# A change to a kernel

A Trainium2 kernel in Tile for eight cores. Each change is traced through the code before it is run; then its result is given, and at the end why.

## The reference

~~~python
import numpy as np
import jax
import jax.numpy as jnp
def _softmax(x, axis=-1):
    return jax.nn.softmax(x, axis=axis)
def _gelu(x):
    return jax.nn.gelu(x, approximate=True)
def _silu(x):
    return jax.nn.silu(x)
def _sigmoid(x):
    return jax.nn.sigmoid(x)
def _layernorm(x, axis=-1, eps=1e-05):
    m = jnp.mean(x, axis=axis, keepdims=True)
    v = jnp.var(x, axis=axis, keepdims=True)
    return (x - m) / jnp.sqrt(v + eps)
def _scatter_add(tgt, idx, src, axis=0):
    return tgt.at[idx].add(src)
def _segment_sum(src, seg, n):
    return jax.ops.segment_sum(src, seg, n)
kernel_name = 'mk_prb_d1_jaxref_r4_4f3c0f'
def setup_float32(seed: int=0):
    np.random.seed(seed)
    _w = jnp.asarray
    def _L0_attn_setup():
        import jax, jax.numpy as jnp
        import numpy as np
        N_HEADS = 16
        MAX_DIST = 64
        key = jax.random.key(0)
        ks = jax.random.split(key, 7)
        B, S, D = (16, 128, 256)
        hd = D // N_HEADS
        num_rel = 2 * MAX_DIST + 1
        s = 0.02
        return {'x': jax.random.normal(ks[0], (B, S, D), dtype=jnp.float32), 'Wq': jax.random.normal(ks[1], (D, D), dtype=jnp.float32) * s, 'Wk': jax.random.normal(ks[2], (D, D), dtype=jnp.float32) * s, 'Wv': jax.random.normal(ks[3], (D, D), dtype=jnp.float32) * s, 'Eq': jax.random.normal(ks[4], (num_rel, hd), dtype=jnp.float32) * s, 'Ek': jax.random.normal(ks[5], (num_rel, hd), dtype=jnp.float32) * s, 'Ev': jax.random.normal(ks[6], (num_rel, hd), dtype=jnp.float32) * s}
    _L0_attn_in = _L0_attn_setup()
    def _L0_ffn_setup():
        import jax, jax.numpy as jnp
        import numpy as np
        NUM_EXPERTS = 8
        NUM_SELECTED = 2
        EXPERT_CAPACITY = 128
        NUM_GROUPS = 8
        def _routing(xg, w_router):
            G, T, H = xg.shape
            logits = jnp.einsum('gth,he->gte', xg, w_router)
            probs = jax.nn.softmax(logits, axis=-1)
            _gate, idx = jax.lax.top_k(probs, NUM_SELECTED)
            idx_kt = jnp.swapaxes(idx, 1, 2).reshape(G, -1)
            expert_mask = jax.nn.one_hot(idx_kt, NUM_EXPERTS, dtype=jnp.int32)
            priority = jnp.cumsum(expert_mask, axis=1) * expert_mask - 1
            priority = priority.reshape(G, NUM_SELECTED, T, NUM_EXPERTS)
            priority = jnp.swapaxes(priority, 1, 2).max(axis=2)
            dispatch = jax.nn.one_hot(priority, EXPERT_CAPACITY, dtype=xg.dtype)
            combine = probs[..., None] * dispatch
            return (dispatch, combine)
        key = jax.random.key(0)
        k1, k2, k3, k4 = jax.random.split(key, 4)
        B, S, H, F = (8, 512, 256, 1024)
        return {'x': jax.random.normal(k1, (B, S, H), jnp.float32), 'w_router': jax.random.normal(k2, (H, NUM_EXPERTS), jnp.float32) * 0.02, 'wi': jax.random.normal(k3, (NUM_EXPERTS, H, F), jnp.float32) * 0.02, 'wo': jax.random.normal(k4, (NUM_EXPERTS, F, H), jnp.float32) * 0.02}
    _L0_ffn_in = _L0_ffn_setup()
    _d = {'L0_attn_x': _L0_attn_in['x'], 'L0_attn_Wq': _L0_attn_in['Wq'], 'L0_attn_Wk': _L0_attn_in['Wk'], 'L0_attn_Wv': _L0_attn_in['Wv'], 'L0_attn_Eq': _L0_attn_in['Eq'], 'L0_attn_Ek': _L0_attn_in['Ek'], 'L0_attn_Ev': _L0_attn_in['Ev'], 'L0_ffn_w_router': _L0_ffn_in['w_router'], 'L0_ffn_wi': _L0_ffn_in['wi'], 'L0_ffn_wo': _L0_ffn_in['wo']}
    _x0 = _d['L0_attn_x']
    _d['L0_attn_x'] = jax.random.normal(jax.random.fold_in(jax.random.key(0), 1), (8, 1024, 256), dtype=_x0.dtype)
    del _x0
    return _d
def reference_float32(L0_attn_x, L0_attn_Wq, L0_attn_Wk, L0_attn_Wv, L0_attn_Eq, L0_attn_Ek, L0_attn_Ev, L0_ffn_w_router, L0_ffn_wi, L0_ffn_wo):
    def _L0_attn_ref(x, Wq, Wk, Wv, Eq, Ek, Ev):
        import jax, jax.numpy as jnp
        import numpy as np
        N_HEADS = 16
        MAX_DIST = 64
        B, S, D = x.shape
        H = N_HEADS
        hd = D // H
        r = jnp.arange(S)
        rel = jnp.clip(r[:, None] - r[None, :], -MAX_DIST, MAX_DIST) + MAX_DIST
        def proj(W):
            return jnp.einsum('bsd,de->bse', x, W).reshape(B, S, H, hd).transpose(0, 2, 1, 3)
        q, k, v = (proj(Wq), proj(Wk), proj(Wv))
        a_q = Eq[rel]
        a_k = Ek[rel]
        a_v = Ev[rel]
        content = jnp.einsum('bhld,bhmd->bhlm', q, k)
        rel_k = jnp.einsum('bhld,lmd->bhlm', q, a_k)
        rel_q = jnp.einsum('bhmd,lmd->bhlm', k, a_q)
        pos_pos = jnp.einsum('lmd,lmd->lm', a_q, a_k)
        scale = 1.0 / hd ** 0.5
        logits = (content + rel_k + rel_q + pos_pos) * scale
        attn = jax.nn.softmax(logits, axis=-1)
        out = jnp.einsum('bhlm,bhmd->bhld', attn, v) + jnp.einsum('bhlm,lmd->bhld', attn, a_v)
        return out.transpose(0, 2, 1, 3).reshape(B, S, D)
    def _L0_ffn_ref(x, w_router, wi, wo):
        import jax, jax.numpy as jnp
        import numpy as np
        NUM_EXPERTS = 8
        NUM_SELECTED = 2
        EXPERT_CAPACITY = 128
        NUM_GROUPS = 8
        def _routing(xg, w_router):
            G, T, H = xg.shape
            logits = jnp.einsum('gth,he->gte', xg, w_router)
            probs = jax.nn.softmax(logits, axis=-1)
            _gate, idx = jax.lax.top_k(probs, NUM_SELECTED)
            idx_kt = jnp.swapaxes(idx, 1, 2).reshape(G, -1)
            expert_mask = jax.nn.one_hot(idx_kt, NUM_EXPERTS, dtype=jnp.int32)
            priority = jnp.cumsum(expert_mask, axis=1) * expert_mask - 1
            priority = priority.reshape(G, NUM_SELECTED, T, NUM_EXPERTS)
            priority = jnp.swapaxes(priority, 1, 2).max(axis=2)
            dispatch = jax.nn.one_hot(priority, EXPERT_CAPACITY, dtype=xg.dtype)
            combine = probs[..., None] * dispatch
            return (dispatch, combine)
        B, S, H = x.shape
        T = B * S // NUM_GROUPS
        xg = x.reshape(NUM_GROUPS, T, H)
        dispatch, combine = _routing(xg, w_router)
        expert_in = jnp.einsum('gth,gtec->gech', xg, dispatch)
        h = jax.nn.gelu(jnp.einsum('gech,ehf->gecf', expert_in, wi))
        expert_out = jnp.einsum('gecf,efh->gech', h, wo)
        out = jnp.einsum('gech,gtec->gth', expert_out, combine)
        return out.reshape(B, S, H)
    x = L0_attn_x
    xn = _layernorm(x, axis=-1)
    x = x + _L0_attn_ref(xn, L0_attn_Wq, L0_attn_Wk, L0_attn_Wv, L0_attn_Eq, L0_attn_Ek, L0_attn_Ev) + _L0_ffn_ref(xn, L0_ffn_w_router, L0_ffn_wi, L0_ffn_wo)
    return x
_drawn_inputs = setup_float32
def setup_float32(seed=0):
    import zlib
    import numpy as np
    out = dict(_drawn_inputs(seed))
    spreads = {}
    factors = {'L0_attn_Wq': 8.0,
     'L0_attn_Wk': 8.0,
     'L0_attn_Wv': 5.299,
     'L0_attn_Eq': 8.0,
     'L0_attn_Ek': 8.0,
     'L0_attn_Ev': 3.396,
     'L0_ffn_w_router': 2.834,
     'L0_ffn_wi': 2.693}
    for name, (base, spread) in spreads.items():
        noise = np.random.default_rng([zlib.crc32(name.encode()), seed]).standard_normal(out[name].shape)
        drawn = base * np.exp(spread * noise) if base else spread * noise
        out[name] = jnp.asarray(drawn.astype(out[name].dtype))
    for name, factor in factors.items():
        out[name] = (out[name] * factor).astype(out[name].dtype)
    return out
def setup_inputs():
    return {k: jnp.asarray(v).astype(jnp.bfloat16) for k, v in setup_float32(0).items()}
def reference(**inputs):
    out = reference_float32(**{k: v.astype(jnp.float32) for k, v in inputs.items()})
    return jax.tree.map(lambda v: v.astype(jnp.bfloat16), out)
~~~

## The kernel

This version passes the check below. Parts that the changes do not touch are left out, as marked.

~~~python
import concourse.bass as bass
from concourse import mybir
# ... lines 3 to 8 stand in the diff
RW = 32 * 192 + 64
def input_shard_spec():
    return {"L0_attn_x": (("core_a", "core_b", "hbm"), None, None)}
def kernel(tc, ins, outs):
    from contextlib import ExitStack
    nc = tc.nc
    V, S, G, PE = nc.vector, nc.scalar, nc.gpsimd, nc.tensor
    x_d = ins["L0_attn_x"]
    out = outs[0]
    def mm(o, lhsT, rhs, start=True, stop=True):
# ... lines 19 to 24 stand in the diff
        base = es.enter_context(tc.sbuf_pool(name="base", bufs=1))
        lgp = es.enter_context(tc.psum_pool(name="lgp", bufs=2))
        pop = es.enter_context(tc.psum_pool(name="pop", bufs=1))
        msp = es.enter_context(tc.psum_pool(name="msp", bufs=3))
        def bank(name="mb"):
            return msp.tile([128, 512], F32, name=name, tag="mb")
        mo = ExitStack()
        mpool = mo.enter_context(tc.sbuf_pool(name="mpool", bufs=1, side="right"))
        eo_ = ExitStack()
        early = eo_.enter_context(tc.sbuf_pool(name="early", bufs=1, side="right"))
        xt = base.tile([128, 8, 256], BF, name="xt")
        xv = x_d[0].rearrange("(t p) d -> p t d", p=128)
        for c in range(4):
            nc.sync.dma_start(out=xt[:, 2 * c:2 * c + 2, :], in_=xv[:, 2 * c:2 * c + 2, :])
        Er, Eb = {}, {}
        for nm in ("q", "k", "v"):
            d = ins["L0_attn_E" + nm]
            Er[nm] = early.tile([128, 16], BF, name="Er" + nm)
            nc.scalar.dma_start(out=Er[nm][:], in_=d[0:128, :])
            Eb[nm] = early.tile([128, 2, 16], BF, name="Eb" + nm)
            nc.scalar.dma_start(out=Eb[nm][:, 0, :], in_=d[0:1, :].partition_broadcast(128))
            nc.scalar.dma_start(out=Eb[nm][:, 1, :], in_=d[128:129, :].partition_broadcast(128))
        Er1q = early.tile([128, 16], BF, name="Er1q")
        nc.scalar.dma_start(out=Er1q[:], in_=ins["L0_attn_Eq"][1:129, :])
        Wraw = {}
        for nm in ("q", "k", "v"):
            Wraw[nm] = early.tile([128, 2, 256], BF, name="W" + nm)
            nc.sync.dma_start(out=Wraw[nm][:], in_=ins["L0_attn_W" + nm][:, :].rearrange("(k p) e -> p k e", p=128))
        wr = early.tile([128, 2, 8], BF, name="wr")
        nc.sync.dma_start(out=wr[:], in_=ins["L0_ffn_w_router"][:, :].rearrange("(k p) e -> p k e", p=128))
        ident = base.tile([128, 128], BF, name="ident")
        identL = base.tile([128, 128], BF, name="identL")
        identR = base.tile([128, 128], BF, name="identR")
# ... lines 58 to 64 stand in the diff
                        base=0, channel_multiplier=1)
        G.affine_select(out=anti[:], in_=ones[:], pattern=[[1, 128]], compare_op=ALU.is_equal, fill=0.0,
                        base=-127, channel_multiplier=1)
        G.memset(mneg["q"][:], -1.0)
        G.memset(mneg["k"][:], -1.0)
        G.affine_select(out=mneg["q"][:], in_=mneg["q"][:], pattern=[[1, 128]], compare_op=ALU.is_ge, fill=0.0,
                        base=-127, channel_multiplier=1)
        G.affine_select(out=mneg["k"][0:64], in_=mneg["k"][0:64], pattern=[[1, 128]], compare_op=ALU.is_ge, fill=0.0,
                        base=-63, channel_multiplier=1)
        G.affine_select(out=mneg["k"][64:128], in_=mneg["k"][64:128], pattern=[[1, 128]], compare_op=ALU.is_ge,
# ... lines 75 to 81 stand in the diff
        V.tensor_copy(identR[64:128, 64:128], ident[64:128, 64:128])
        pidx = base.tile([128, 1], I32, name="pidx")
        pmod = base.tile([128, 1], I32, name="pmod")
        rowc = base.tile([128, 2], F32, name="rowc")
        G.iota(pidx[:], pattern=[[0, 1]], base=0, channel_multiplier=1)
        V.tensor_single_scalar(pmod[:], pidx[:], 31, op=ALU.bitwise_and)
        V.tensor_scalar(rowc[:, 0:1], pmod[:], 17.0, None, op0=ALU.is_equal)
        V.tensor_scalar(rowc[:, 1:2], pmod[:], 16.0, None, op0=ALU.is_equal)
        A = {nm: base.tile([128, 4, 1024], BF, name="A" + nm) for nm in ("q0", "q1", "k0", "k1")}
        Vt = [base.tile([128, 8, 288], BF, name=f"V{i}") for i in range(2)]
        EVT = base.tile([128, 256, 16], BF, name="EVT")
        EVC = base.tile([128, 64, 2, 16], BF, name="EVC")
        OT = base.tile([128, 4, 1024], BF, name="OT")
# ... lines 95 to 109 stand in the diff
            V.memset(s_[:, 64:].rearrange("p (n c) -> p n c", c=192)[:, :, 128:192], 0.0)
        for i in range(2):
            V.memset(Vt[i][:], 1.0)
        st = early.tile([128, 8, 6], F32, name="st")
        mv = early.tile([128, 8, 2], F32, name="mv")
        rstd = early.tile([128, 8], F32, name="rstd")
        nmr = early.tile([128, 8], F32, name="nmr")
        epst = early.tile([128, 1], F32, name="epst")
        V.memset(epst[:], 1e-5)
        for t in range(8):
            V.bn_stats(st[:, t, :], xt[:, t, :])
# ... lines 121 to 123 left out
        V.scalar_tensor_tensor(nmr[:], mv[:, :, 0], -1.0, rstd[:], op0=ALU.mult, op1=ALU.mult)
        xh = mpool.tile([128, 8, 256], BF, name="xh")
        xhT = early.tile([128, 2, 1024], BF, name="xhT")
        xlT = early.tile([128, 2, 1024], BF, name="xlT")
        Wp = {}
        for nm in ("q", "k"):
            Wp[nm] = early.tile([128, 2, 16, 32], BF, name="Wp" + nm)
            G.memset(Wp[nm][:], 0.0)
            for k in range(2):
                G.tensor_copy(Wp[nm][:, k, :, 0:16], Wraw[nm][:, k, :].rearrange("p (h d) -> p h d", d=16))
        Dd = {}
        for nm in ("q", "k", "v"):
            Dd[nm] = early.tile([128, 2, 16], BF, name="D" + nm)
            for i in range(2):
                V.tensor_tensor(Dd[nm][:, i, :], Er[nm][:], Eb[nm][:, i, :], op=ALU.subtract)
        Dq1 = early.tile([128, 16], BF, name="Dq1")
        V.tensor_tensor(Dq1[:], Er1q[:], Eb["q"][:, 0, :], op=ALU.subtract)
        ppt = early.tile([128, 2, 16], F32, name="ppt")
# ... lines 142 to 154 left out
        for n, (tab, mov) in enumerate(((TK, anti), (TQ, ident))):
            tp = bank("tp")
# ... lines 157 to 172 left out
        for hf in range(2):
            for k in range(2):
                tp = bank("tp")
# ... lines 176 to 179 left out
        def proj(g):
            for a, nm in enumerate(("k", "q")):
                b0 = 2 if nm == "k" else 0
                for hf in range(2):
                    pj = bank("pj")
                    for k in range(2):
                        mm(pj[:], Wp[nm][:, k, 4 * g:4 * g + 4, :], xhT[:, k, hf * 512:(hf + 1) * 512], k == 0, k == 1)
                    for i in range(2):
                        dst = A[nm + str(i)][:, g, hf * 512:(hf + 1) * 512]
                        bv = bvec[:, b0 + i:b0 + i + 1]
                        if i == 0:
                            S.activation(dst, pj[:], ACTF.Identity, bias=bv)
                        else:
                            V.tensor_scalar(dst, pj[:], bv, None, op0=ALU.add)
        proj(0)
        for t in range(8):
            pj = bank("pj")
            for k in range(2):
                mm(pj[:, 0:256], xhT[:, k, t * 128:(t + 1) * 128], Wraw["v"][:, k, :], k == 0, k == 1)
            for i in range(2):
                V.tensor_tensor(Vt[i][:, t, 0:272].rearrange("p (h d) -> p h d", d=17)[:, :, 0:16],
                                pj[:, 0:256].rearrange("p (h d) -> p h d", d=16),
                                Eb["v"][:, i:i + 1, :].to_broadcast([128, 16, 16]), op=ALU.add)
        def ev_tables():
            zt = early.tile([128, 16], BF, name="zt")
# ... lines 205 to 209 left out
            G.memset(EVC[:], 0.0)
            for i, sc in enumerate((scr0[:, :], scr1[:, :])):
                er = early.tile([128, 128, 16], BF, name="er")
                nc.sync.dma_start(out=er[:], in_=bass.AP(tensor=sc.tensor, offset=sc.offset + 16,
                                                         ap=[[16, 128], [16, 128], [1, 16]]))
                for c4 in range(4):
                    tp = bank("tp")
                    mm(tp[:], anti[:], er[:, c4 * 32:c4 * 32 + 32, :])
                    S.copy(EVT[:, i * 128 + c4 * 32:i * 128 + c4 * 32 + 32, :],
# ... lines 219 to 226 stand in the diff
                for tt in range(2):
                    t = t2 * 2 + tt
                    xf = early.tile([128, 256], F32, name="xf", bufs=2)
                    xl = early.tile([128, 256], BF, name="xl", bufs=2)
                    G.tensor_scalar(xf[:], xt[:, t, :], mv[:, t, 0:1], rstd[:, t:t + 1],
                                    op0=ALU.subtract, op1=ALU.mult)
                    G.tensor_tensor(xl[:], xf[:], xh[:, t, :], op=ALU.subtract)
                    for k in range(2):
                        mm(tp[:, k * 256 + tt * 128:k * 256 + (tt + 1) * 128], xl[:, k * 128:(k + 1) * 128], ident[:])
                V.tensor_copy(xlT[:, :, t2 * 256:(t2 + 1) * 256], tp[:].rearrange("p (k l) -> p k l", k=2))
            lgs = early.tile([128, 8, 8], F32, name="lgs")
            m8 = early.tile([128, 8, 8], F32, name="m8")
            rp = bank("rp")
            for t in range(8):
                for n, (src, k) in enumerate(((xhT, 0), (xhT, 1), (xlT, 0), (xlT, 1))):
                    mm(rp[:, t * 8:t * 8 + 8], src[:, k, t * 128:(t + 1) * 128], wr[:, k, :], n == 0, n == 3)
            V.tensor_copy(lgs[:], rp[:, 0:64].rearrange("p (t e) -> p t e", e=8))
            for t in range(8):
                V.max(m8[:, t, :], lgs[:, t, :])
            mk = early.tile([128, 2, 8, 8], BF, name="mk")
            for kk in range(2):
                V.tensor_tensor(mk[:, kk], lgs[:], m8[:, :, kk:kk + 1].to_broadcast([128, 8, 8]), op=ALU.is_equal)
            pr = early.tile([128, 8, 8], F32, name="pr")
            ssum = early.tile([128, 8], F32, name="ssum")
            V.tensor_tensor(pr[:], lgs[:], m8[:, :, 0:1].to_broadcast([128, 8, 8]), op=ALU.subtract)
# ... lines 252 to 268 stand in the diff
            nc.sync.dma_start(out=w[:], in_=ins["L0_ffn_wi"][e].rearrange("(k p) f -> p k f", p=128))
            wts["i", e] = w
        def load_wo(e):
            w = wpool.tile([128, 8, 256], BF, name="wo")
# ... lines 273 to 304 stand in the diff
                        for ff in range(4):
                            f = hf * 4 + ff
                            for k in range(2):
                                mm(hp[:, ff * 128:(ff + 1) * 128], wi[:, k, f * 128:(f + 1) * 128], ein[:, k, :],
# ... lines 309 to 329 stand in the diff
                for s in "qk":
                    src = A["k0"] if s == "q" else A["q0"]
                    tab = TQ if s == "q" else TK
                    for jp in range(2):
                        stg = stgs[stn[0] % 3]
                        stn[0] += 1
                        for th in range(2):
                            kb = [bank("kb") for _ in range(2)]
                            for tt in range(4):
                                T = th * 4 + tt
                                for jj in range(2):
                                    rows = slice(32 * (2 * jp + jj), 32 * (2 * jp + jj) + 32)
                                    mm(kb[jj][:, tt * 128:(tt + 1) * 128], src[rows, g, 128 * T:128 * T + 128], tab[rows, :])
                            for jj in range(2):
                                for tt in range(4):
                                    n = 64 + (jj * 8 + th * 4 + tt) * 192
                                    c = 127
                                    V.scalar_tensor_tensor(stg[:, n:n + 128], mneg[s][:],
                                                           kb[jj][:, tt * 128 + c:tt * 128 + c + 1],
                                                           kb[jj][:, tt * 128:tt * 128 + 128], op0=ALU.mult, op1=ALU.add)
                            yield
                        d = skw[g, s]
                        if jp == 0:
# ... lines 353 to 360 stand in the diff
            return bass.AP(tensor=a.tensor, offset=off, ap=[[RW - 1, 64], [8 * 192, nj], [192, nT], [1, n]])
        bsel = {}
        def load_b(hf, g):
            i = (hf * 4 + g) % NB
            bsel[hf, g] = (bqs[i], bks[i])
            for s, b in (("q", bqs[i]), ("k", bks[i])):
                d = skw[g, s]
                for h in range(2):
                    ps = slice(64 * h, 64 * h + 64)
                    nc.sync.dma_start(out=b[ps, :, 64 * h:64 * h + 768].rearrange("p j (t c) -> p j t c", c=192),
                                      in_=skew(d, 64 * h, 0, 4, 4 * hf, 4, 64 * h, 192))
                if s == "q" and hf == 0:
                    nc.sync.dma_start(out=b[0:64, :, 768:832], in_=skew(d, 0, 0, 4, 4, 1, 0, 64)[:, :, 0])
                if s == "q" and hf == 1:
                    nc.sync.dma_start(out=b[64:128, :, 0:64], in_=skew(d, 64, 0, 4, 3, 1, 192, 64)[:, :, 0])
        PW = {}
        def step(g, hf, T, po, first, last):
            lo = hf * 512
            dl = 128 * T
            Tl = T - 4 * hf
            P = pp_.tile([128, 4, 512], BF, name="P")
            bd = min(max(dl + 64, lo), lo + 512)
            pieces = [(i, a, b) for i, a, b in ((0, lo, bd), (1, bd, lo + 512)) if b > a]
            diag = 0 <= Tl < 4
            left = T > 0 and 1 <= Tl <= 4
            right = T < 7 and -1 <= Tl <= 2
            if diag or left or right:
                bq, bk = bsel[hf, g]
            for pair in range(2):
                lg = lgp.tile([128, 2, 512], F32, name="lg", tag="lg")
                js = [(jj, pair * 2 + jj) for jj in range(2)]
                for jj, j in js:
                    rows = slice(32 * j, 32 * j + 32)
                    for n, (i, a, b) in enumerate(pieces):
                        mm(lg[:, jj, a - lo:b - lo], A[f"k{i}"][rows, g, dl:dl + 128], A[f"q{i}"][rows, g, a:b], n == 0, False)
                for jj, j in js:
                    if diag:
                        o = lg[:, jj, dl - lo:dl - lo + 128]
                        mm(o, ident[:], bq[:, j, 192 * Tl + 64:192 * Tl + 192], False, False)
                        mm(o, bk[:, j, 192 * Tl + 64:192 * Tl + 192], ident[:], False, True)
                    if left:
                        mm(lg[:, jj, dl - 64 - lo:dl - lo], identL[:], bq[:, j, 192 * Tl:192 * Tl + 64], False, False)
                    if right:
                        mm(lg[:, jj, dl + 128 - lo:dl + 192 - lo], identR[:], bq[:, j, 192 * Tl + 192:192 * Tl + 256], False, False)
                for jj, j in js:
                    if left:
                        mm(lg[0:64, jj, dl - 64 - lo:dl - lo], bk[:, j, 192 * Tl:192 * Tl + 64], ident[:, 64:128], False, True)
                    if right:
                        mm(lg[64:128, jj, dl + 128 - lo:dl + 192 - lo], bk[:, j, 192 * Tl + 192:192 * Tl + 256],
# ... lines 410 to 435 stand in the diff
            pd = PW["d"][:].rearrange("p l t g j -> p l (t g j)")
            pc = PW["c"][:].rearrange("p l t g j -> p l (t g j)")
            for b in range(4):
                rb = bank("rb")
                rv4 = rb[0:64, :].rearrange("p (h i d) -> p h i d", h=2, i=16)
                for i in range(16):
                    mm(rv4[:, :, i, :], pc[:, b * 16 + i, :], EVC[:, b * 16 + i, :, :], i == 0, False)
                for h in range(2):
                    for i in range(16):
                        pl = h * 64 + b * 16 + i
                        mm(rv4[:, h, i, :], pd[:, pl, :], EVT[:, 64 + pl, :], False, h == 1 and i == 15)
# ... lines 447 to 449 left out
            for dh in range(2):
                tb = bank("tb")
                for d8 in range(8):
                    mm(tb[:, d8 * 64:(d8 + 1) * 64], RV[:, (dh * 8 + d8) // 4, (d8 % 4) * 128:(d8 % 4) * 128 + 128], ident[0:64, 0:64])
                V.tensor_copy(RVT[:, :, dh * 8:dh * 8 + 8], tb[:].rearrange("p (d x) -> p x d", d=8))
            return RVT
        def finalize(hf, RVT, mine, fin):
            for tl in range(4):
                t = hf * 4 + tl
                tp = bank("tp")
                for g in range(4):
                    mm(tp[:, g * 128:(g + 1) * 128], OT[:, g, t * 128:(t + 1) * 128], ident[:])
                tv = tp[:].rearrange("p (h d) -> p h d", d=32)
                rc = fin.tile([128, 16, 1], F32, name="rc", bufs=2)
                nm_ = fin.tile([128, 16, 16], F32, name="nm_", bufs=2)
                V.reciprocal(rc[:], tv[:, :, 16:17])
                V.tensor_tensor(nm_[:], tv[:, :, 0:16], RVT[:, tl * 16:(tl + 1) * 16, :], op=ALU.add)
                V.tensor_tensor(nm_[:], nm_[:], rc[:].to_broadcast([128, 16, 16]), op=ALU.mult)
                V.tensor_tensor(mine[:, tl, :], nm_[:].rearrange("p h d -> p (h d)"), xt[:, t, :], op=ALU.add)
        def send(hf, mine, every):
# ... lines 470 to 475 left out
            for r in range(8):
                (nc.sync if r % 2 == 0 else nc.scalar).dma_start(
                    out=out[r, hf * 512:(hf + 1) * 512].rearrange("(t p) d -> p t d", p=128), in_=every[:, r])
        def chain(*gens):
            for gen in gens:
                yield from gen
        def advance(gen, n):
            for _ in range(n):
                if next(gen, "end") == "end":
# ... lines 485 to 526 stand in the diff
                    fin2 = es.enter_context(tc.sbuf_pool(name="fin2", bufs=1, side="right"))
                    mines = [fin2.tile([128, 4, 256], BF, name=f"mine{h}") for h in range(2)]
# ... lines 529 to 536 stand in the diff
~~~

## The check

Each version is built for the chip and then run in the instruction-level simulator with its race detector on. The run must end, and the outputs must be finite and agree with the reference within bounds. A version can fail by a data race, a semaphore race, a deadlock, NaN or inf, wrong values, a read of memory that it has not written, or a refusal by the build. The simulator fills memory that was never written with NaN and refuses most reads of bytes that still belong to an earlier tile. Tile gives a tile its slot at its first write; tiles of one tag take their slots in the order in which the code first writes them, while other ready work may be reordered; a deadlock over slots is found when the kernel is built.

## Change 1, to the kernel above

~~~diff
--- before.py
+++ after.py
@@ -3,6 +3,7 @@
 BF = mybir.dt.bfloat16
 F32 = mybir.dt.float32
 I32 = mybir.dt.int32
+U32 = mybir.dt.uint32
 ALU = mybir.AluOpType
 ACTF = mybir.ActivationFunctionType
 AX = mybir.AxisListType
@@ -19,6 +20,8 @@
         return PE.matmul(o, lhsT=lhsT, rhs=rhs, start=start, stop=stop, skip_group_check=True)
     scr0 = nc.dram_tensor("scr0", [256, 16], BF, kind="Internal")
     scr1 = nc.dram_tensor("scr1", [256, 16], BF, kind="Internal")
+    xbuf = nc.dram_tensor("xbuf", [1024, 256], BF, kind="Internal")
+    ebuf = nc.dram_tensor("ebuf", [1024, 256], BF, kind="Internal")
     skw = {(g, s): nc.dram_tensor(f"skw{g}{s}", [128, RW], BF, kind="Internal") for g in range(4) for s in "qk"}
     es = ExitStack()
     with es:
@@ -58,7 +61,7 @@
         ones = base.tile([128, 128], BF, name="ones")
         triu = base.tile([128, 128], BF, name="triu")
         anti = base.tile([128, 128], BF, name="anti")
-        iota_c = base.tile([128, 128], BF, name="iota_c")
+        iota_e = base.tile([128, 8], F32, name="iota_e")
         mneg = {s: base.tile([128, 128], BF, name="mneg" + s) for s in "qk"}
         V.memset(ones[:], 1.0)
         G.affine_select(out=ident[:], in_=ones[:], pattern=[[-1, 128]], compare_op=ALU.is_equal, fill=0.0,
@@ -75,7 +78,7 @@
                         fill=0.0, base=-127, channel_multiplier=1)
         G.affine_select(out=triu[:], in_=ones[:], pattern=[[1, 128]], compare_op=ALU.is_ge, fill=0.0,
                         base=0, channel_multiplier=-1)
-        G.iota(iota_c[:], pattern=[[1, 128]], base=0, channel_multiplier=0, allow_small_or_imprecise_dtypes=True)
+        G.iota(iota_e[:], pattern=[[128, 8]], base=0, channel_multiplier=0, allow_small_or_imprecise_dtypes=True)
         V.memset(identL[:], 0.0)
         V.memset(identR[:], 0.0)
         V.tensor_copy(identL[0:64, 0:64], ident[0:64, 0:64])
@@ -95,15 +98,14 @@
         OTp = base.tile([128, 4, 1024], BF, name="OTp")
         TK = base.tile([128, 128], BF, name="TK")
         TQ = base.tile([128, 128], BF, name="TQ")
-        NB = 3
+        NB = 2
         bqs = [base.tile([128, 4, 832], BF, name=f"bq{i}") for i in range(NB)]
         bks = [base.tile([128, 4, 832], BF, name=f"bk{i}") for i in range(NB)]
         for b in bks:
             V.memset(b[64:128, :, 0:64], 0.0)
             V.memset(b[0:64, :, 768:832], 0.0)
         pp_ = es.enter_context(tc.sbuf_pool(name="pp_", bufs=3))
-        st_ = ExitStack()
-        stp = st_.enter_context(tc.sbuf_pool(name="stp", bufs=1))
+        stp = es.enter_context(tc.sbuf_pool(name="stp", bufs=1))
         stgs = [stp.tile([128, 64 + 16 * 192], BF, name=f"stg{i}") for i in range(3)]
         for s_ in stgs:
             V.memset(s_[:, 0:64], 0.0)
@@ -219,8 +221,11 @@
                            tp[:].rearrange("p (c d) -> p c d", d=16))
             G.tensor_copy(EVC[64:128, :, 0, :], EVT[64:128, 192:256, :])
             G.tensor_copy(EVC[0:64, :, 1, :], EVT[0:64, 0:64, :])
-        slot = mpool.tile([128, 8, 8], F32, name="slot")
-        prb = mpool.tile([128, 8, 8], BF, name="prb")
+        idx = mpool.tile([128, 2, 8], U32, name="idx")
+        pk = mpool.tile([128, 2, 8], F32, name="pk")
+        zx = mpool.tile([128, 256], BF, name="zx")
+        V.memset(zx[:], 0.0)
+        nc.sync.dma_start(out=xbuf[:, :].rearrange("(p n) d -> p n d", n=8), in_=zx[:].unsqueeze(1).to_broadcast([128, 8, 256]))
         def router():
             for t2 in range(4):
                 tp = bank("tp")
@@ -252,17 +257,28 @@
             S.activation(pr[:], pr[:], ACTF.Exp)
             V.reduce_sum(ssum[:], pr[:], axis=AX.X)
             V.reciprocal(ssum[:], ssum[:])
-            V.tensor_tensor(prb[:], pr[:], ssum[:].unsqueeze(2).to_broadcast([128, 8, 8]), op=ALU.mult)
+            V.tensor_tensor(pr[:], pr[:], ssum[:].unsqueeze(2).to_broadcast([128, 8, 8]), op=ALU.mult)
             cp = bank("cp")
             mkf = mk[:].rearrange("p k t e -> p (k t) e")
             mm(cp[:, 0:128], triu[:], mk[:].rearrange("p k t e -> p (k t e)"), True, False)
             for s in range(15):
                 mm(cp[:, (s + 1) * 8:128], ones[:], mkf[:, s:s + 1, :].to_broadcast([128, 15 - s, 8]), False, s == 14)
-            cm = early.tile([128, 2, 64], F32, name="cm")
-            V.tensor_tensor(cm[:], cp[:, 0:128].rearrange("p (k f) -> p k f", k=2),
-                            mk[:].rearrange("p k t e -> p k (t e)"), op=ALU.mult)
-            V.scalar_tensor_tensor(slot[:].rearrange("p t e -> p (t e)"), cm[:, 0, :], -1.0, cm[:, 1, :],
-                                   op0=ALU.add, op1=ALU.add)
+            cm = early.tile([128, 3, 2, 8, 8], F32, name="cm")
+            rd = early.tile([128, 3, 2, 8], F32, name="rd")
+            V.tensor_tensor(cm[:, 0], cp[:, 0:128].rearrange("p (k t e) -> p k t e", k=2, t=8), mk[:], op=ALU.mult)
+            for kk in range(2):
+                V.tensor_tensor(cm[:, 1, kk], mk[:, kk], iota_e[:].unsqueeze(1).to_broadcast([128, 8, 8]), op=ALU.mult)
+                V.tensor_tensor(cm[:, 2, kk], mk[:, kk], pr[:], op=ALU.mult)
+            V.reduce_sum(rd[:].rearrange("p a k t -> p (a k t)"), cm[:].rearrange("p a k t e -> p (a k t) e"), axis=AX.X)
+            V.tensor_copy(pk[:], rd[:, 2])
+            ovf = early.tile([128, 2, 8], F32, name="ovf")
+            V.tensor_scalar(ovf[:], rd[:, 0], 128.5, 4096.0, op0=ALU.is_gt, op1=ALU.mult)
+            V.scalar_tensor_tensor(ovf[:], rd[:, 0], -1.0, ovf[:], op0=ALU.add, op1=ALU.add)
+            V.tensor_tensor(idx[:], ovf[:], rd[:, 1], op=ALU.add)
+            for kk in range(2):
+                for t in range(8):
+                    G.indirect_dma_start(out=xbuf[:, :], out_offset=bass.IndirectOffsetOnAxis(ap=idx[:, kk, t:t + 1], axis=0),
+                                         in_=xh[:, t, :], in_offset=None, bounds_check=1023, oob_is_err=False)
         wts = {}
         def load_wi(e):
             w = wpool.tile([128, 2, 1024], BF, name="wi")
@@ -273,32 +289,22 @@
             nc.sync.dma_start(out=w[:], in_=ins["L0_ffn_wo"][e].rearrange("(k p) f -> p k f", p=128))
             wts["o", e] = w
         def moe():
-            DT = mpool2.tile([128, 8, 1024], BF, name="DT")
-            eo = mpool2.tile([128, 8, 256], BF, name="eo")
             hst = mpool2.tile([128, 4, 8, 128], BF, name="hst")
-            sprs = mpool2.tile([128, 8], F32, name="sprs")
+            gth = mpool2.tile([128, 8, 2, 256], BF, name="gth")
+            G.memset(gth[:], 0.0)
+            load_wi(0)
             for eb in range(2):
                 for e in range(4 * eb, 4 * eb + 4):
-                    load_wi(e)
-                    De = wpool.tile([128, 8, 128], BF, name="De")
-                    for t in range(8):
-                        G.tensor_scalar(De[:, t, :], iota_c[:], slot[:, t, e:e + 1], None, op0=ALU.is_equal)
+                    if e % 4 < 3:
+                        load_wi(e + 1)
+                    xs = wpool.tile([128, 256], BF, name="xs")
+                    nc.sync.dma_start(out=xs[:], in_=xbuf[e * 128:(e + 1) * 128, :])
                     gp = bank("gp")
                     for k in range(2):
-                        for t in range(8):
-                            mm(gp[:, k * 128:(k + 1) * 128], xh[:, t, k * 128:(k + 1) * 128], De[:, t, :], t == 0, t == 7)
-                    for t in range(8):
-                        mm(gp[:, 256:257], De[:, t, :], prb[:, t, e:e + 1], t == 0, t == 7)
+                        mm(gp[:, k * 128:(k + 1) * 128], xs[:, k * 128:(k + 1) * 128], ident[:])
                     ein = wpool.tile([128, 2, 128], BF, name="ein")
                     V.tensor_copy(ein[:], gp[:, 0:256].rearrange("p (k c) -> p k c", k=2))
-                    V.tensor_copy(sprs[:, e:e + 1], gp[:, 256:257])
                     yield
-                    for hf in range(2):
-                        tp = bank("tp")
-                        for tt in range(4):
-                            mm(tp[:, tt * 128:(tt + 1) * 128], De[:, hf * 4 + tt, :], ident[:])
-                        V.tensor_copy(DT[:, e, hf * 512:(hf + 1) * 512], tp[:])
-                        yield
                     wi = wts["i", e]
                     for hf in range(2):
                         hp = bank("hp")
@@ -309,21 +315,31 @@
                                    k == 0, k == 1)
                         V.tensor_copy(hst[:, e % 4, hf * 4:hf * 4 + 4, :], hp[:].rearrange("p (f c) -> p f c", f=4))
                         yield
+                load_wo(4 * eb)
                 for e2 in range(4):
                     S.activation(hst[:, e2], hst[:, e2], ACTF.Gelu_apprx_tanh)
+                if eb == 0:
+                    load_wi(4)
                 for e in range(4 * eb, 4 * eb + 4):
-                    load_wo(e)
+                    if e % 4 < 3:
+                        load_wo(e + 1)
                     ep = bank("ep")
                     for f in range(8):
                         mm(ep[:, 0:256], hst[:, e % 4, f, :], wts["o", e][:, f, :], f == 0, f == 7)
-                    V.tensor_scalar(eo[:, e, :], ep[:, 0:256], sprs[:, e:e + 1], None, op0=ALU.mult)
+                    eo = wpool.tile([128, 256], BF, name="eo")
+                    V.tensor_copy(eo[:], ep[:, 0:256])
+                    nc.sync.dma_start(out=ebuf[e * 128:(e + 1) * 128, :], in_=eo[:])
                     yield
             for t in range(8):
-                fp = bank("fp")
-                for e in range(8):
-                    mm(fp[:, 0:256], DT[:, e, t * 128:(t + 1) * 128], eo[:, e, :], e == 0, e == 7)
-                V.tensor_tensor(xt[:, t, :], fp[:, 0:256], xt[:, t, :], op=ALU.add)
-                yield
+                for kk in range(2):
+                    G.indirect_dma_start(out=gth[:, t, kk, :], out_offset=None, in_=ebuf[:, :],
+                                         in_offset=bass.IndirectOffsetOnAxis(ap=idx[:, kk, t:t + 1], axis=0),
+                                         bounds_check=1023, oob_is_err=False)
+            for t in range(8):
+                tm = wpool.tile([128, 256], F32, name="tm")
+                V.scalar_tensor_tensor(tm[:], gth[:, t, 0, :], pk[:, 0, t:t + 1], xt[:, t, :], op0=ALU.mult, op1=ALU.add)
+                V.scalar_tensor_tensor(xt[:, t, :], gth[:, t, 1, :], pk[:, 1, t:t + 1], tm[:], op0=ALU.mult, op1=ALU.add)
+            yield
         stn = [0]
         def tables():
             for g in range(4):
@@ -353,8 +369,6 @@
                             nc.sync.dma_start(out=d[:, 0:64 + 16 * 192], in_=stg[:])
                         else:
                             nc.sync.dma_start(out=d[:, 64 + 16 * 192:RW], in_=stg[:, 64:])
-                if g < NB:
-                    load_b(0, g)
         def skew(d, p0, j0, nj, T0, nT, d0, n):
             a = d[:, :]
             off = a.offset + p0 * (RW - 1) + 63 + (j0 * 8 + T0) * 192 + d0
@@ -410,26 +424,39 @@
                            ident[:, 0:64], False, True)
                 S.activation(P[:, pair * 2:pair * 2 + 2, :], lg[:], ACTF.Exp, scale=0.25)
             if diag:
-                G.tensor_copy(PW["d"][:, :, Tl, g, :].rearrange("p l j -> p j l"), P[:, :, dl - lo:dl - lo + 128])
+                G.tensor_copy(PW["d"][:, :, Tl, g, :], P[:, :, dl - lo:dl - lo + 128].rearrange("p j l -> p l j"))
             if left:
-                G.tensor_copy(PW["c"][0:64, :, Tl - 1, g, :].rearrange("p l j -> p j l"), P[0:64, :, dl - 64 - lo:dl - lo])
+                with tc.high_priority():
+                    V.tensor_copy(PW["c"][0:64, :, Tl - 1, g, :], P[0:64, :, dl - 64 - lo:dl - lo].rearrange("p j l -> p l j"))
             if right:
-                G.tensor_copy(PW["c"][64:128, :, Tl + 1, g, :].rearrange("p l j -> p j l"), P[64:128, :, dl + 128 - lo:dl + 192 - lo])
-            for j in range(4):
-                h = 4 * g + j
-                for pi, (i, a, b) in enumerate(pieces):
-                    mm(po[32 * j:32 * j + 32, a - lo:b - lo], Vt[i][:, T, h * 17:h * 17 + 32],
-                       P[:, j, a - lo:b - lo], first and pi == 0, last)
+                with tc.high_priority():
+                    V.tensor_copy(PW["c"][64:128, :, Tl + 1, g, :], P[64:128, :, dl + 128 - lo:dl + 192 - lo].rearrange("p j l -> p l j"))
+            def pv():
+                for j in range(4):
+                    h = 4 * g + j
+                    for pi, (i, a, b) in enumerate(pieces):
+                        mm(po[32 * j:32 * j + 32, a - lo:b - lo], Vt[i][:, T, h * 17:h * 17 + 32],
+                           P[:, j, a - lo:b - lo], first and pi == 0, last)
+            return pv
+        pend = []
+        def flush():
+            while pend:
+                pend.pop(0)()
         def run(hf, g, Ts, partial):
             po = pop.tile([128, 512], F32, name="po")
+            lo = hf * 512
             for n, T in enumerate(Ts):
-                step(g, hf, T, po, n == 0, n == len(Ts) - 1)
+                pv = step(g, hf, T, po, n == 0, n == len(Ts) - 1)
+                flush()
+                pend.append(pv)
                 yield
-            lo = hf * 512
-            if partial:
-                V.tensor_copy(OTp[:, g, lo:lo + 512], po[:])
-            else:
-                V.tensor_tensor(OT[:, g, lo:lo + 512], po[:], OTp[:, g, lo:lo + 512], op=ALU.add)
+            def evac():
+                with tc.high_priority():
+                    if partial:
+                        V.tensor_copy(OTp[:, g, lo:lo + 512], po[:])
+                    else:
+                        V.tensor_tensor(OT[:, g, lo:lo + 512], po[:], OTp[:, g, lo:lo + 512], op=ALU.add)
+            pend.append(evac)
         def rel_v(hf, rvp):
             RV = OTp[0:64, :, hf * 512:hf * 512 + 512]
             RVT = rvp.tile([128, 64, 16], BF, name="RVT")
@@ -485,42 +512,56 @@
                     return False
             return True
         ev_tables()
-        A_ = [run(hf, g, (5, 6, 7) if hf == 0 else (0, 1, 2), True) for g in range(4) for hf in range(2)]
+        pw_ = es.enter_context(tc.sbuf_pool(name="pw_", bufs=1))
+        fin = pw_
+        PW.update({"d": pw_.tile([128, 128, 4, 4, 4], BF, name="PWd"), "c": pw_.tile([128, 64, 4, 4, 4], BF, name="PWc")})
+        G.memset(PW["c"][64:128, :, 0], 0.0)
+        def A_(g):
+            return chain(run(0, g, (5, 6, 7), True), run(1, g, (0, 1, 2), True))
+        def B_(hf, g):
+            return run(hf, g, (4, 3, 2, 1, 0) if hf == 0 else (3, 4, 5, 6, 7), False)
         tg = tables()
-        advance(tg, 8)
-        n = 0
-        for g in range(4):
-            if g < 3:
-                proj(g + 1)
-            for n, _ in enumerate(chain(A_[2 * g], A_[2 * g + 1])):
-                advance(tg, 2 if n < 2 else 1)
-            if g == 2:
-                router()
-        while advance(tg, 1):
-            pass
-        st_.close()
+        proj(1)
+        advance(tg, 2)
+        for _ in A_(0):
+            advance(tg, 1)
+        load_b(0, 0)
+        proj(2)
+        proj(3)
+        for n, _ in enumerate(A_(1)):
+            advance(tg, 2 if n < 2 else 1)
+        load_b(0, 1)
+        router()
+        for _ in B_(0, 0):
+            advance(tg, 1)
+        for _ in A_(2):
+            advance(tg, 1)
+        load_b(0, 2)
         eo_.close()
         mpool2 = mo.enter_context(tc.sbuf_pool(name="mpool2", bufs=1, side="right", reuse_waits="tile"))
         wpool = mo.enter_context(tc.sbuf_pool(name="wpool", bufs=2, side="right", reuse_waits="tile"))
-        pw_ = es.enter_context(tc.sbuf_pool(name="pw_", bufs=1))
-        PW.update({"d": pw_.tile([128, 128, 4, 4, 4], BF, name="PWd"), "c": pw_.tile([128, 64, 4, 4, 4], BF, name="PWc")})
-        G.memset(PW["c"][64:128, :, 0], 0.0)
         mg = moe()
-        fin = es.enter_context(tc.sbuf_pool(name="fin", bufs=1, side="left"))
-        for g in range(4):
-            for _ in run(0, g, (4, 3, 2, 1, 0), False):
-                advance(mg, 2)
-            if g + NB < 4:
-                load_b(0, g + NB)
-            elif g + NB < 8:
-                load_b(1, g + NB - 4)
+        for _ in B_(0, 1):
+            advance(tg, 2)
+        while advance(tg, 1):
+            pass
+        for _ in A_(3):
+            advance(mg, 1)
+        load_b(0, 3)
+        for _ in B_(0, 2):
+            advance(mg, 1)
+        load_b(1, 0)
+        for _ in B_(0, 3):
+            advance(mg, 1)
+        load_b(1, 1)
+        flush()
         RVT = rel_v(0, fin)
         G.memset(PW["c"][64:128, :, 0], 0.0)
         G.memset(PW["c"][0:64, :, 3], 0.0)
         for g in range(4):
-            for n, _ in enumerate(run(1, g, (3, 4, 5, 6, 7), False)):
-                advance(mg, 2)
-                if g == 2 and n == 0:
+            for n, _ in enumerate(B_(1, g)):
+                advance(mg, 1)
+                if g == 3 and n == 0:
                     while advance(mg, 1):
                         pass
                     mo.close()
@@ -529,8 +570,9 @@
                     everys = [fin2.tile([128, 8, 4, 256], BF, name=f"every{h}") for h in range(2)]
                     finalize(0, RVT, mines[0], fin2)
                     send(0, mines[0], everys[0])
-            if g + NB < 4:
-                load_b(1, g + NB)
+            if g < 2:
+                load_b(1, g + 2)
+        flush()
         RVT = rel_v(1, fin)
         finalize(1, RVT, mines[1], fin2)
         send(1, mines[1], everys[1])
~~~

### Trace

1. Hunks in order.
- `U32` is added.
- `xbuf` and `ebuf`, DRAM [1024,256] bf16, are added.
- `iota_c` becomes `iota_e` [128,8] f32, filled by `pattern=[[128, 8]]`.
- `NB` goes from 3 to 2, and `stp` moves into `es`.
- `slot` and `prb` give way to `idx`, `pk` and `zx`, with a zero fill of `xbuf`.
- The router now computes `cm`, `rd`, `ovf` and `idx`, then issues 16 indirect scatters.
- `moe` loads `xs` from `xbuf`, stores `eo` to `ebuf`, gathers into `gth`, and combines into `xt`.
- `tables()` loses its `load_b` call.
- `step` returns a deferred `pv`. `run` keeps `pend`, and the evacuation is deferred too.
- The driver is reordered, with `load_b` called by hand between runs.

2. Router indices. `rd[:, 0]` is the 1-based position, `rd[:, 1]` is 128e, and `rd[:, 2]` is the probability. Position 1 of expert 3 gives 0 + 384 = 384. Position 128 of expert 7 gives 127 + 896 = 1023, in bounds. Position 129 gives 128 + 4096 or more, above `bounds_check=1023`, so the row is skipped. All values are small integers, exact in fp32, written to U32. The Trainium skill's DMA page requires destination indices to be unique within one scatter. Each in-range (expert, position) pair belongs to one token and choice, so this holds.

3. Can a gather read unwritten rows? `ebuf` is stored for e = 0..7, 128 rows each, covering all 1024 rows before the gathers. Skipped rows of `gth` keep the zeros of `G.memset(gth[:], 0.0)`. `xbuf` is zero-filled before the scatters in code order. This closes.

4. Weight slots, two per tag. `load_wi(0)` and `load_wi(1)` fill both. At e=1, `load_wi(2)` takes slot 0, whose readers were all emitted in trip 0. `load_wi(4)` replaces weight 2 after its matmuls. `wo` follows the same pattern, with `load_wo(4)` after weight 2's readers. No cycle.

5. Deferred work. Does the single `po` slot cycle? At the end of a run, `pend` holds the last `pv` and then `evac`. The next run emits its first `step`, and `flush()` emits both of those before that run's first `pv` is even appended. The new `po` is therefore first written after the old one is read. `P` has three slots and at most two are pending. `flush()` also stands before each `rel_v`, so `OTp` is free to hold `RV`.

6. Space in bytes per partition. The printed large tiles of `base` come to about 103968, `pp_` 12288, `stp` 18816, and `pw_` 24576 + 2048, about 162 KB together. The right side is at most `mpool` 4736 + `mpool2` 16384 + `wpool` 21504 = 42624. That is about 204.3 KB against about 212,800 bytes, with about 8 KB left for the small tiles, which take a few hundred bytes. `fin2` takes about 39 KB once `mo` is closed. PSUM is 4 + 1 + 3 = 8 banks. Both fit.

7. `bqs`/`bks` rotation with `NB = 2`. (0,0) uses slot 0, (0,1) slot 1, (0,2) slot 0 after `B_(0, 0)`, (0,3) slot 1 after `B_(0, 1)`, (1,0) slot 0 after `B_(0, 2)`, (1,1) slot 1 after `B_(0, 3)`, and (1,2) and (1,3) after `B_(1, 0)` and `B_(1, 1)`. No buffer is overwritten in code before its readers. The corners of `bk` are zeroed for both slots.

8. `PW` coverage for hf=0. Diagonals cover Tl 0..3. Left writes rows 0:64 at index 0..3. Right writes rows 64:128 at 1..3, and index 0 is memset. For hf=1, left writes 0..2 and index 3 is memset, while right writes 0..3. The `A_` runs have Tl 5..7 or −4..−2, so they need no `bsel`. This closes.

9. Who writes `skw` before the moved `load_b` reads it? Formerly, for g below `NB` = 3, `load_b(0, g)` stood inside `tables()`, after all four strip stores of that g. It now depends on how far `tg` has been advanced. Per g, `tables()` runs s (2) × jp (2) × th (2), and the `yield` stands inside the `th` loop, giving 8 yields. The stores `nc.sync.dma_start(out=d[:, ...], in_=stg...)` stand after the `th` loop. The store for a given jp is therefore emitted only when the generator is resumed past its second yield.

10. Counting `next` calls: `advance(tg, 2)` gives 2. `A_(0)` chains runs of (5,6,7) and (0,1,2), so 6 yields with `advance(tg, 1)` each, for a total of 8.
- Advance 3 resumes past yield 2 and stores q, jp=0.
- Advance 5 stores q, jp=1.
- Advance 7 stores k, jp=0.
- Advance 8 stops at yield 8, with k, jp=1, th=1 computed in `stg`.
- The store `out=d[:, 64 + 16 * 192:RW]` for `skw[0,"k"]` needs advance 9.
`load_b(0, 0)` is called at 8.

11. Does `load_b(0, 0)` read that half? It calls `skew(d, 64 * h, 0, 4, 4 * hf, 4, 64 * h, 192)`, with nj=4 and j stride `8 * 192`. For h=0, j=2, T=0, p=0 the column is 63 + 16·192 = 3135, and the 192-element run goes on to 3326. Columns from 64 + 3072 = 3136 up belong to the unissued store. j=2 and j=3 are therefore read almost wholly from DRAM bytes no earlier instruction writes. The store emitted by the next advance comes later in program order, so dependency tracking makes it wait for the read and does not repair it.

12. Is the value consumed? `B_(0, 0)` begins with T=4: Tl=4 makes `left` true, and pair 1 runs `mm(lg[0:64, jj, ...], bk[:, j, 768:832], ...)` for j=2,3. Rows 64:128 of that slice come from the load. T=3 then uses `bk[:, j, 640:768]` in the diagonal matmul. What the load puts in `bk` would enter `lg`, pass through `Exp` into `P`, then `po`, `OT` and `out`.

13. The second group repeats it. `A_(1)` advances 2+2+1+1+1+1 = 8, for a total of 16, and g=1's last k store needs 17 before `load_b(0, 1)`. For g=2 the total is 16 + 5 + 6 = 27, at least 25, so that one is complete. g=3 follows `while advance(tg, 1)`, also complete.

14. Weighing. Slots, space, indices and deferred `pv` hold. The missing store in steps 10 to 12 is certain on every schedule, because it is fixed by the order of emission. The root is a read of unwritten DRAM. As described, the simulator fills such bytes with NaN, so the expected first symptom is NaN in `bk` and the logits. An outright unwritten-read report is the near alternative.

Verdict before the run: it produces NaN or inf (chance of passing: 4 in 100).

### Result

The version produced NaN or inf.

~~~text
concourse.bass_interp.WorkerFailure: Worker process crashed during simulation: 1 (exit code 1), 2 (exit code 1), 3 (exit code 1), 4 (exit code 1), 5 (exit code 1), 6 (exit code 1), 7 (exit code 1), 8 (exit code 1)
Worker 1 raised bass_rust.NonfiniteError: skw0k has 96224 nan elements, 48.94205729166667%
(The other workers' errors are in this exception's `raised`, and on stderr.)
~~~

## Trying a fix

Steps 9 to 13 found this fault. The message's `skw0k` is step 11's buffer: partition p of j=2 starts p+1 columns below 3136, so 2080 elements are written and 98304 - 2080 = 96224 of 196608 are NaN, exactly the count and percentage reported.

~~~diff
--- before.py
+++ after.py
@@ -523,5 +523,5 @@
         tg = tables()
         proj(1)
-        advance(tg, 2)
+        advance(tg, 3)
         for _ in A_(0):
             advance(tg, 1)
~~~

The totals become 9 before `load_b(0, 0)`, 17 before `load_b(0, 1)` and 28 before `load_b(0, 2)`, against 9, 17 and 25 needed, so all four groups are stored before they are read. The extra trips touch g=1 after `proj(1)` and g=2 after `proj(2)`, so their inputs exist. No space is added. The remaining risk is a fault in the scatter, gather or deferred work that the early NaN hid; the trace supports these parts, so a pass is likely. Chance of passing: 83 in 100.

The patched version passed the check.

The run confirms that one more resumption before `A_(0)` is enough for the check; the patched version was not run on a chip. The patch cures the fault: each last "k" store is now emitted before its load. It keeps the whole change and adds no wait beyond those on the stores. The same edit mends g=1, which no run tested alone. The margin for g=0 and g=1 is nil, so a yield added in `tables()` ahead of either group's last "k" store would bring the fault back unless the driver also resumes it once more.

## Why change 1 failed

The deciding rule comes from the code: a store emitted later cannot feed an earlier read. In the kernel before the change, g = 0, 1 and 2 were protected by `load_b(0, g)` inside `tables()`, after all stores of that g.

On a chip the load would also precede the store, and `bk` would receive whatever DRAM held. Wrong logits are likely; not run. This is harm, not only a checker objection.

The trace in hindsight. The cause was right; step 10 decided it, and the counts of steps 11 and 13 recount correctly. Step 6's byte sums also hold, though it never adds the `early` pool, which now overlaps `pw_`. Step 14's expected first symptom, "NaN in `bk` and the logits", did not come: the message names the DRAM source. The result settles its doubt between NaN and an unwritten-read report. Step 13's second instance, for g=1, was not reached in the failing run. No verdict step rested on left-out lines.

To carry over. When a load is moved out of a generator to its driver, count resumptions against yields, and check that the generator was resumed past the yield preceding the last store the load reads.
